# A change to a kernel

A Trainium2 kernel in raw Bass. Each change is traced through the code before it is run; then its result is given, and at the end why.

## The inputs

The reference program's inputs, by name, type and shape:

~~~text
x: float32 [625, 512]
src: int32 [20625]
dst: int32 [20625]
edge_type_2: int32 [20625]
L0_gnn_basis1: float32 [30, 512, 512]
L0_gnn_att1: float32 [2, 30]
L0_gnn_gate_w1: float32 [2, 512, 1]
L0_gnn_root1: float32 [512, 512]
L0_gnn_bias1: float32 [512]
L0_gnn_basis2: float32 [30, 512, 512]
L0_gnn_att2: float32 [2, 30]
L0_gnn_gate_w2: float32 [2, 512, 1]
L0_gnn_root2: float32 [512, 512]
L0_gnn_bias2: float32 [512]
L0_mix_W_qkv: float32 [512, 1536]
L0_mix_W_out: float32 [512, 512]
L0_mix_b_out: float32 [512]
L0_ffn_Wr: float32 [512, 8]
L0_ffn_br: float32 [8]
L0_ffn_W1: float32 [8, 512, 512]
L0_ffn_b1: float32 [8, 512]
L0_ffn_W2: float32 [8, 512, 512]
L0_ffn_b2: float32 [8, 512]
L1_gnn_W1: float32 [512, 128]
L1_gnn_b1: float32 [128]
L1_gnn_a1s: float32 [128]
L1_gnn_a1d: float32 [128]
L1_gnn_Wsk1: float32 [512, 128]
L1_gnn_bsk1: float32 [128]
L1_gnn_g1: float32 [128]
L1_gnn_be1: float32 [128]
L1_gnn_Wh1: float32 [16, 128, 512]
L1_gnn_bh1: float32 [16, 512]
L1_gnn_Wh2: float32 [16, 512, 128]
L1_gnn_bh2: float32 [16, 128]
L1_gnn_Wsk2: float32 [128, 1024]
L1_gnn_bsk2: float32 [1024]
L1_gnn_W2: float32 [128, 1024]
L1_gnn_b2: float32 [1024]
L1_gnn_a2s: float32 [1024]
L1_gnn_a2d: float32 [1024]
L1_gnn_g2: float32 [1024]
L1_gnn_be2: float32 [1024]
L1_gnn_Wsk3: float32 [1024, 512]
L1_gnn_bsk3: float32 [512]
L1_gnn_W3: float32 [1024, 512]
L1_gnn_b3: float32 [512]
L1_gnn_a3s: float32 [512]
L1_gnn_a3d: float32 [512]
L1_gnn_g3: float32 [512]
L1_gnn_be3: float32 [512]
L1_mix_Wq: float32 [512, 512]
L1_mix_Wkv: float32 [1024, 512]
L1_ffn_Wg: float32 [512, 8]
L1_ffn_W1: float32 [8, 512, 128]
L1_ffn_b1: float32 [8, 128]
L1_ffn_W2: float32 [8, 128, 512]
L1_ffn_b2: float32 [8, 512]
~~~

## The kernel

This version passes the check below. Parts that the changes do not touch are left out, as marked.

~~~python
from contextlib import ExitStack
import concourse.bass as bass
from concourse import mybir
ALU = mybir.AluOpType
ACT = mybir.ActivationFunctionType
AX_X = mybir.AxisListType.X
F32 = mybir.dt.float32
FR = mybir.dt.float32r
F16 = mybir.dt.float16
I32 = mybir.dt.int32
U32 = mybir.dt.uint32
P = 125
# ... lines 13 to 44 left out
    def wait_ge(self, sem, value):
        if self.have.get(id(sem), 0) < value:
            self.have[id(sem)] = value
            self.eng.wait_ge(sem, value)
class Tally:
    def __init__(self, sem):
        self.sem, self.n = sem, 0
# ... lines 52 to 56 left out
        self.slot, self.sem, self.full, self.free, self.read = slot, sem, full, free, read
class Slots:
    def __init__(self, sems, tallies):
        self.sems, self.tallies = sems, tallies
        self.n, self.free, self.at, self.held, self.uses = [0] * 4, [[], [], [], []], 0, set(), {}
    def take(self, key, *who, incs=1, slot=None, keep=False):
        i = slot
        if i is None:
            while self.at in self.held:
                self.at = (self.at + 1) % 4
            i = self.at
            self.at = (i + 1) % 4
# ... lines 69 to 78 left out
def build(nc, A, out):
    ctx = ExitStack()
    with ctx:
        def sb(name, shape, dt=F32):
            return ctx.enter_context(nc.sbuf_tensor(name, shape, dt))
        def sem(name):
            return ctx.enter_context(nc.semaphore(name))
        PS = ctx.enter_context(nc.psum_tensor("PS", [128, 4096], F32))
# ... lines 87 to 114 left out
        eb1 = sb("eb1", [128, 8])
        eps = sb("eps", [128, 1])
        wa = sb("wa", [128, 2, 8])
        flags = sm[0:1, 0:3, :, :].rearrange("p k c e -> p (k c e)").rearrange("p (b g) -> p b g", b=NT)
        met = sb("met", [1, NS])
        imet = sb("imet", [1, NS], I32)
        ioff = sb("ioff", [1, 8], I32)
        pfx = sb("pfx", [128, 2, 12])
        imore = sb("imore", [128, 4, MORE], I32)
        key = sb("key", [128, NT])
        zf = sb("zf", [1, 2])
        zt = sb("zt", [128, 1])
        iz = sb("iz", [1, 1], I32)
        gidx = sb("gidx", [128, NT], U32)
        gint, gnum = sb("gint", [128, 2, NT], I32), sb("gnum", [128, 4, NT])
        y_dram = nc.dram_tensor("y_dram", (1025, 512), F32, kind="Internal").ap()
        arena = (nc.sbuf_base + 63) // 64 * 64
        sb("slab", [128, 48320 + 16])
        AR = nc.alloc_sbuf_tensor_at("AR", [128, 48320], F32, offset=arena)
        def fr(name, off, *dims, p=128):
            return nc.alloc_sbuf_tensor_at(name, [p, *dims], FR, offset=arena + 4 * off)
        def f32(v):
            return v.bitcast(F32)
        def ar(off, *dims, p=128):
            n = 1
            for d in dims:
                n *= d
            v = AR[0:p, off:off + n]
            if len(dims) == 1:
                return v
            names = "abcdefgh"[:len(dims)]
            return v.rearrange("p (%s) -> p %s" % (" ".join(names), " ".join(names)),
                               **{k: d for k, d in zip(names, dims)})
        def sl(i, a, b, p=128):
            return PS[0:p, i * 1024 + a:i * 1024 + b]
        def cols(c):
            return slice(c * P, (c + 1) * P)
        def runs(v, r):
            v = v.rearrange("p (a h i) -> p a h i", h=2, i=16)
            return v[:, :, ::-1, :] if r else v
        def wide(f, o):
            for a, b in WIDE:
                ins = f(o, a, b)
            return ins
        oXN, oXT, oG, oZ, oW1, oW2, oR2, oRING, oA, oOT, oB = (
            0, 2560, 5120, 10240, 15440, 19536, 23632, 25680, 31824, 33872, 40496)
        oD = (42048, 45184)
        oWH, oW1C, oSG, oXA, oBV, oPT, oTM, oE = 31824, 40016, 40016, 41284, 15440, 22112, 25304, 28432
        XN = ar(oXN, NT, 512)
        XT = ar(oXT, 4, N)
        Dp = [ar(o, NT, NP) for o in oD]
        D0, D1 = (d[:, :, 0:N] for d in Dp)
        Di = Dp[1].bitcast(I32)[:, :, 0:N]
        Dr = [fr("Dr%d" % i, oD[i], NT, NP) for i in range(2)]
        GXh = fr("GXh", oG, 2, NT, 512, p=P)
        GXl = [fr("GXl%d" % i, o, 2, NT, 512, p=P) for i, o in enumerate((oOT, oRING))]
        ZT = ar(oZ, 2, 4, N)
        W = [ar(oW1, 2, 4, 512), ar(oW2, 2, 4, 512)]
        Am = ar(oA, 2, 18, 48)
        amask, att = ar(oW2, 18, 16), ar(oW2 + 512, 18, 2, 2)
        ring = ar(oR2, 5, 3, 512)
        ei = ar(oOT, 3, EP).bitcast(I32)
        ef = ar(oB + 1024, 3, EP, p=P)
        ge_ = ar(oOT + 512, NT + 1, EP, p=P)
        ind = ar(oOT + 1536, NT, EP, p=P)
        nsrc = ar(oA + 1728, EP, p=P)
        sums = [ar(oOT + o, NT, NP, p=P) for o in (3136, 0)]
        oh = [(oG if k < 8 else oG + 5120) + 640 * (k % 8) for k in range(16)]
        def oh_src(g, t):
            return ar(oh[g % 2 * 8 + t - SEGS[g][0]], 320, p=P).bitcast(F16)
        def oh_dst(g, t):
            return ar(oh[g % 2 * 8 + t - SEGS[g][0]] + 320, 320, p=P).bitcast(F16)
        def by_act(g):
            u, v = SEGS[g]
            return range(u, min(u + BY_ACT, v))
        def by_dve(g):
            return range(by_act(g).stop, SEGS[g][1])
        low = ar(oG + 7 * 640, 320, p=1).bitcast(F16)
        bias1, bias1r = ar(oB, 512, p=33), fr("bias1r", oB + 1024, 512, p=33)
        gw = [ar(oB, 2, 512), ar(oB - 374, 2, 512)]
        bias2, bias_out = ar(oB + 512, 512, p=P), ar(oB, 512, p=P)
        R1, R1e = ar(oA, 4, 512), ar(oZ + 2552, 4, 512)
        R2 = ar(oR2, 4, 512)
        Wqkv = ar(oRING, 4, 1536)
        WO = ar(oW1 + 2048, 4, 512)
        OT = ar(oOT + 3750, 4, N)
        CB = PS[:, 3584:4096]
        bank = [PS[0:P, 512 * c:512 * c + 512] for c in range(4)]
        d_x, d_cst, d_iota, d_edge, d_att, d_gw0, d_gw1 = (sem("d_" + n) for n in ("x", "cst", "iota", "edge", "att", "gw0", "gw1"))
        d_bias, d_bias2, d_bout, d_route, d_head, d_r1e, d_r1, d_r2 = (
            sem("d_" + n) for n in ("bias", "bias2", "bout", "route", "head", "r1e", "r1", "r2"))
        d_wqkv, d_wo, d_fb2, d_wc1, d_wc2, d_mq, d_mkv = (sem("d_" + n) for n in ("wqkv", "wo", "fb2", "wc1", "wc2", "mq", "mkv"))
        d_gat, d_a1, d_bb1, d_w2, d_bb2, d_w3, d_bb3, d_ew1, d_ew2, d_eb2 = (
            sem("d_" + n) for n in ("gat", "a1", "bb1", "w2", "bb2", "w3", "bb3", "ew1", "ew2", "eb2"))
        d_ring = [sem("d_ring%d" % i) for i in range(5)]
        d_e1 = [sem("d_e1_%d" % i) for i in range(4)]
        d_e2 = [sem("d_e2_%d" % i) for i in range(4)]
        d_wh = [sem("d_wh%d" % i) for i in range(4)]
        d_out, d_zero, d_back = sem("d_out"), sem("d_zero"), sem("d_back")
        d_rows = [sem("d_rows%d" % q) for q in range(4)]
        gidx_ready, x_gath = sem("gidx_ready"), sem("x_gath")
        pool_const, pool_mix, pool_c, pool_xl, pool_xs, pool_wl = (
            sem("pool_" + n) for n in ("const", "mix", "c", "xl", "xs", "wl"))
        pe_full = [sem("pe_full%d" % i) for i in range(4)]
        combo_done, seg_done = sem("combo_done"), sem("seg_done")
        bh_full, by_full, back_done, rows_done = (sem(n) for n in ("bh_full", "by_full", "back_done", "rows_done"))
        act_read, dve_read = sem("act_read"), sem("dve_read")
        act_step, dve_step, pool_step = sem("act_step"), sem("dve_step"), sem("pool_step")
        ln_var, ln_sd, xn_ready = sem("ln_var"), sem("ln_sd"), sem("xn_ready")
        flags_ready, am_ready, nsrc_ready, dst_ready, src_dve, src_act, w_ready = (
            sem(n) for n in ("flags_ready", "am_ready", "nsrc_ready", "dst_ready", "src_dve", "src_act", "w_ready"))
        k_ready, flush_done, d_added, d_kept, many_ready, iz_ready = (
            sem(n) for n in ("k_ready", "flush_done", "d_added", "d_kept", "many_ready", "iz_ready"))
        gxh_ready, gxl_ready, dr_ready = sem("gxh_ready"), sem("gxl_ready"), sem("dr_ready")
        phi_min, phi_exp, mix_den, mn_ready = sem("phi_min"), sem("phi_exp"), sem("mix_den"), sem("mn_ready")
        lg_full, l0_read, lg_read, soft_exp, soft_in, pfx_ready, off_ready, dgk_ready = (
            sem(n) for n in ("lg_full", "l0_read", "lg_read", "soft_exp", "soft_in", "pfx_ready", "off_ready", "dgk_ready"))
        mt_ready, xh_ready = sem("mt_ready"), sem("xh_ready")
        sel_ready, pt_ready, h1_ready, yh_ready, yl_ready, fbh_ready, fbl_ready, more_ready = (
            sem(n) for n in ("sel_ready", "pt_ready", "h1_ready", "yh_ready", "yl_ready", "fbh_ready", "fbl_ready", "more_ready"))
        x_ffn, wab_ready, sc_ready, num_exp, num_ready, x_mix = (
            sem(n) for n in ("x_ffn", "wab_ready", "sc_ready", "num_exp", "num_ready", "x_mix"))
        gl_ready, gate_ready = sem("gl_ready"), sem("gate_ready")
        pool_x, nm_ready, brh_ready, br_ready = (sem(n) for n in ("pool_x", "nm_ready", "brh_ready", "br_ready"))
        row_score, gat_out, x1_hi, x1_split, wh_hi, hm_hi, hm_lo, acc_done, xa_ready = (
            sem(n) for n in ("row_score", "gat_out", "x1_hi", "x1_split", "wh_hi", "hm_hi", "hm_lo", "acc_done", "xa_ready"))
        top_ready, tp_ready, gelu_in, gelu_done, hs_sum, hs_hi, hs_lo, w2_hi, w2_lo = (
            sem(n) for n in ("top_ready", "tp_ready", "gelu_in", "gelu_done", "hs_sum", "hs_hi", "hs_lo", "w2_hi", "w2_lo"))
        psum = Slots(pe_full, {"act": Tally(act_read), "dve": Tally(dve_read)})
        qT = {0: ar(oOT, 4, N), 1: ar(oG, 4, N)}
        tb = {0: [ar(oOT + 2500 + 625 * i, 625) for i in range(2)], 1: [ar(oG + 2500 + 625 * i, 625) for i in range(2)]}
        KV = {0: ar(oRING + 5120, 4, 128), 1: ar(oG + 3750, 4, 128)}
        KS = {0: ar(oRING + 5632, 4, 128), 1: ar(oG + 4262, 4, 128)}
        kr = {0: ar(5060, NT, 512), 1: ar(oZ, NT, 512)}
        vr = {0: ar(7620, NT, 4, 130), 1: ar(oZ + 2560, NT, 4, 130)}
        Wq1, Wkv1 = ar(oWH + 2048, 4, 512), ar(oWH + 4096, 4, 1024)
        Wq = {0: Wqkv[:, :, 0:512], 1: Wq1}
        Wkv = {0: Wqkv[:, :, 512:1536], 1: Wkv1}
        d_q, d_kv = {0: d_wqkv, 1: d_mq}, {0: d_wqkv, 1: d_mkv}
        exp_off = [oW1, oRING, oG, oW2]
        EXP1 = [ar(o, 4, 512) for o in exp_off]
        EXP2 = [ar(o + 2048, 4, 512) for o in exp_off]
        fb2 = ar(oB + 1024, 512, p=8)
        XH, XL = fr("XH", oG, NT, 512, p=P), fr("XL", oG + 2560, NT, 512, p=P)
        M, EM = sm[0:P, 5, :, :], sm[0:P, 4, :, :]
        G = pfx[0:P, 1, 4:12]
        dgk = ar(4096, NT, P, p=P)
        co, mo, mo8, mkey, mexp, fbm, fbt = (ar(4728 + o, *d) for o, *d in (
            (0, 2, 8), (16, 3, 32), (112, 2, 8), (128, MORE), (132, MORE), (136, MORE, 4), (152, 4, 8)))
        Sel = [fr("Sel%d" % c, (23632, 24264, 24896, 29776, 30408)[c], NP, p=P) for c in range(NT)]
        PTx = [fr("PTx%d" % q, oR2 + 632 * q, N) for q in range(2)]
        XS = ar(0, 4, 768)
        h1 = [ar(3072 + 512 * q, 4, 128) for q in range(2)]
        yh, yl = ([fr("y%s%d" % (x, q), oZ + 1024 * q + 512 * i, 512) for q in range(2)] for i, x in enumerate("hl"))
        ybuf = [ar(29776 + 512 * q, 512) for q in range(4)]
        GT = ar(35920, NT, 512, p=P)
        krow = ar(oZ + 2560, N)
        MT, fbh, fbl = (fr(n, oZ + o, w, p=8) for n, o, w in (("MT", 3200, N), ("fbh", 3832, 512), ("fbl", 4344, 512)))
# ... lines 273 to 285 left out
        wab = ar(31640, 128)
        scr = {1: E[:, 0, 0:128], 2: ar(oZ, 1024), 3: E[:, 0, 0:512]}
        x1r, x1T, acc = ar(oXN + 640, NT, 128), ar(oXN + 1280, 1, N), ar(oXN + 1920, 625)
        W2C = ar(oXT, 2048)
        x1h, x1l = fr("x1h", oPT, NP), fr("x1l", oPT + 632, NP)
        HMh = [fr("HMh%d" % i, (oTM, oG)[i], 4, NP) for i in range(2)]
        HMl = [fr("HMl%d" % i, (oTM, oG)[i] + 4 * NP, 4, NP) for i in range(2)]
        tmp = [ar(o, NP) for o in (oPT + 1264, oPT + 1904, oTM + 8 * NP, oTM + 8 * NP + 640)]
        wsp = [[fr("wh%s%d" % (x, q), oZ + 1024 + 1024 * (2 * q + i), 1024) for i, x in enumerate("hl")] for q in range(2)]
        wh1 = [ar(oWH + 2048 * s, 2, 512) for s in range(4)]
        wh2 = [ar(oWH + 2048 * s + 1024, 2, 4, 128) for s in range(4)]
        sg = [ar(oSG + 640 * i, 625) for i in range(2)]
        x1a = ar(oXA, N)
        W3C = ar(oWH, 2, 8, 512)
        x2r, x2T = ar(oZ, NT, 1024), ar(oG, 8, N)
        h3r, x3r = ar(oZ, NT, 512), ar(oZ + 2560, NT, 512)
        EW1, EW2, eb2 = ar(oRING, 4, 8, 128), ar(oWH, 8, 512), ar(oXT, 512, p=40)
        EW2h, EW2l = ([fr("EW2%s%d" % (x, e), o + 512 * e, 512) for e in range(8)] for x, o in (("h", oD[0]), ("l", oWH)))
        XT2 = ar(oBV, 4, N)
        dsc = ar(oTM + 2500, NT, P, p=P)
        dg = ar(oG, 2, NT, P, p=P)
        TP = [ar(oG + 1250 + 625 * i, 625) for i in range(2)]
        GB = [ar(oG + 2500 + 625 * i, 625) for i in range(4)]
        HSh, HSl = ([fr("HS%s%d" % (x, e), o + 632 * e, N) for e in range(8)] for x, o in (("h", oZ), ("l", oWH + 4096)))
        block = ctx.enter_context(nc.Block())
        @block.tensor
        def _(te):
            pe = Waits(te)
            def slot(u):
                for s, v in u.free:
                    pe.wait_ge(s, v)
            def read(u):
                for s, v in u.read:
                    pe.wait_ge(s, v)
            def chain(o, pairs, start=True, stop=True):
                for i, (l, r) in enumerate(pairs):
                    ins = te.matmul(o, l, r, start=start and i == 0, stop=stop and i == len(pairs) - 1)
                return ins
            def chain2(i, pairs):
                for a, b in WIDE:
                    ins = chain(sl(i, a, b), [(l, r[:, a:b]) for l, r in pairs])
                return ins
            def keep_on(key, n, i):
                u = psum.take(key, slot=i)
                slot(u)
                for _ in range(n):
                    ins = te.matmul(sl(i, 0, 512, P), zer[0:P, 0:P], zer[0:P, :], start=True, stop=True)
                ins.then_inc(u.sem, 1)
            def turn(key, c, src, nk, who, k0=0, slot_=None):
                u = psum.take(key, who, slot=slot_)
                slot(u)
                for k in range(nk):
                    ins = te.transpose(sl(u.slot, k * P, (k + 1) * P), src[0:P, c, (k0 + k) * 128:(k0 + k + 1) * 128],
                                       ident[0:P, 0:P])
                ins.then_inc(u.sem, 1)
            def combos(n, a=0, b=len(PARTS)):
                l = n // 8
                pe.wait_ge(w_ready, n)
                for m, (c, j) in list(enumerate(PARTS))[a:b]:
                    at = ORDER.index(c)
                    pe.wait_ge(d_ring[at // 3], 16 * (n + 1))
                    quarter = [k for k, part in enumerate(PARTS) if part[1] == j]
                    ins = te.matmul(CB[32 * j:32 * j + 32, :], Am[:, l, m, 16 * (n % 2):16 * (n % 2) + 32],
                                    ring[:, at // 3, at % 3, :], start=m == quarter[0], stop=m == quarter[-1])
                    if m in FREES:
                        ins.then_inc(combo_done, 1)
            psum.held.add(3)
            pe.wait_ge(am_ready, 6)
            combos(0)
            pe.wait_ge(pool_const, 1)
            pe.wait_ge(flags_ready, 1)
            for i, (b0, b1) in enumerate(((0, 3), (3, 5))):
                u = psum.take(("cnt", i), "dve")
                slot(u)
                te.matmul(sl(u.slot, 0, (b1 - b0) * EP, 1), ones[0:P, 0:1],
                          ind[:, b0:b1, :].rearrange("p b t -> p (b t)"), start=True, stop=True).then_inc(u.sem, 1)
            pe.wait_ge(d_cst, 16)
            for c in range(NT):
                pe.wait_ge(xn_ready, LN_X + c + 1)
                turn(("xt", 0, c), c, XN, 4, "dve" if c % 2 else "act")
            combos(1)
            for f in psum.free:
                for s, v in f:
                    pe.wait_ge(s, v)
            regs = [ctx.enter_context(te.register("blk%d" % b)) for b in range(NT)]
            meets = [ctx.enter_context(te.register("met%d" % i)) for i in range(2)]
            pe.wait_ge(flags_ready, 2)
            te.reg_load(meets[0], imet[0:1, 0:1])
            for g, (u, v) in enumerate(SEGS):
                first, last = g % PER == 0, g % PER == PER - 1 or g == NS - 1
                for b in range(NT):
                    te.reg_alu(regs[b], meets[g % 2], 1 << b, ALU.bitwise_and)
                if first:
                    for k in range(7):
                        if g:
                            pe.wait_ge(flush_done, NT * (g // PER - 1) + min(NT, (512 * k + 511) // N + 1))
                        te.matmul(PS[0:P, k * 512:(k + 1) * 512], low[0:1, 0:P], low[0:1, 128:640],
                                  start=True, stop=False, skip_group_check=True)
                pe.wait_ge(dst_ready, v)
                pe.wait_ge(src_dve, sum(len(by_dve(i)) for i in range(g + 1)))
                pe.wait_ge(src_act, sum(len(by_act(i)) for i in range(g + 1)))
                for b in range(NT):
                    with te.If_ne(regs[b], 0):
                        for t in range(u, v):
                            for blk, p0, p1 in PIECES:
                                if blk == b:
                                    te.matmul(PS[0:P, p0:p1], oh_dst(g, t)[:, cols(b)], oh_src(g, t)[:, p0 - b * N:p1 - b * N],
                                              start=False, stop=False, skip_group_check=True)
                te.matmul(PS[0:P, 0:8], zer[0:P, 0:P], zer[0:P, 0:8], start=False, stop=True,
                          skip_group_check=True).then_inc(seg_done, 1)
                if g < NS - 1:
                    te.reg_load(meets[(g + 1) % 2], imet[0:1, g + 1:g + 2])
                if AFTER[g]:
                    combos(AFTER[g])
            def root1(c, o):
                for k in range(4):
                    te.matmul(o, XT[:, k, cols(c)], (R1e if c < 4 else R1)[:, k, :], start=k == 0, stop=False)
            def root2(c, o):
                for k in range(4):
                    te.matmul(o, XT[:, k, cols(c)], R2[:, k, :], start=k == 0, stop=False)
            psum.free = [[(flush_done, NT * FLUSHES)] for _ in range(3)] + [[(flush_done, NT * FLUSHES), (w_ready, 16)]]
            psum.held.update((0, 1))
            combos(14, 0, 6)
            pe.wait_ge(d_r1e, 16)
            for s, v in psum.free[0]:
                pe.wait_ge(s, v)
            root1(0, bank[0])
            combos(14, 6, 12)
            root1(1, bank[1])
            combos(14, 12)
            root1(2, bank[2])
            u = psum.take("many", "dve", slot=2)
            slot(u)
            pe.wait_ge(many_ready, 1)
            te.matmul(sl(u.slot, 0, 10, 1), ones[0:P, 0:1], sm[0:P, 3, 0:2, 0:5], start=True, stop=True).then_inc(u.sem, 1)
            combos(15, 0, 6)
            root1(3, bank[3])
            combos(15, 6)
            psum.held.discard(3)
            exact = ctx.enter_context(te.register("exact"))
            pe.wait_ge(iz_ready, 1)
            te.reg_load(exact, iz[0:1, 0:1])
            def z_unit(lay, r, kc):
                u = psum.take(("z", lay, r, kc), "dve" if kc % 2 else "act")
                slot(u)
                for fast in (True, False):
                    with te.If_ne(exact, 0) if fast else te.Else():
                        for a, b in ((0, 314), (314, NP)):
                            for d in range(NT):
                                for x in (GXh, GXl[lay]):
                                    w = x[0:P, r, d, kc * 128:kc * 128 + 128]
                                    o = sl(u.slot, 198 + a, 198 + b)
                                    z = dict(start=d == 0 and x is GXh, stop=d == NT - 1 and x is not GXh)
                                    if fast:
                                        ins = te.matmul(o, w, Dr[r][0:P, d, a:b], **z)
                                    else:
                                        ins = te.matmul(o, f32(w), Dp[r][0:P, d, a:b], **z)
                        ins.then_inc(u.sem, 1)
            for r in range(2):
                pe.wait_ge(gxl_ready, NT * (r + 1))
                pe.wait_ge(dr_ready, NT * (r + 1))
                for kc in range(4):
                    z_unit(0, r, kc)
            def mix_q(L, m, XT):
                u = psum.take(("q", L, m), "dve")
                slot(u)
                chain2(u.slot, [(Wq[L][:, k, m * 128:(m + 1) * 128], XT[:, k, :]) for k in range(4)]).then_inc(u.sem, 1)
            def mix_kv(L, c, XT):
                u = psum.take(("kv", L, c), "act", "dve")
                slot(u)
                for j in range(2):
                    ins = chain(sl(u.slot, 512 * j, 512 * j + 512, P),
                                [(XT[:, k, cols(c)], Wkv[L][:, k, 512 * j:512 * j + 512]) for k in range(4)])
                ins.then_inc(u.sem, 1)
            def mix_sum(L, h):
                u = psum.take(("KV", L, h), "dve", incs=2)
                slot(u)
                for m in (2 * h, 2 * h + 1):
                    o = m % 2 * 512
                    chain(sl(u.slot, o, o + 129), [(kr[L][0:P, c, m * 128:(m + 1) * 128], vr[L][0:P, c, m, 0:129])
                                                   for c in range(NT)]).then_inc(u.sem, 1)
            def mix_out(m):
                d = psum.take(("den", m), "dve")
                slot(d)
                chain2(d.slot, [(KS[0][:, m, :], qT[0][:, m, :])]).then_inc(d.sem, 1)
                u = psum.take(("num", m), "dve")
                slot(u)
                chain2(u.slot, [(KV[0][:, m, :], qT[0][:, m, :])]).then_inc(u.sem, 1)
            def layer1(c):
                u = psum.take(("l1", c), "act", slot=c // 2 if c < 4 else None)
                o = bank[c] if c < 4 else sl(u.slot, 0, 512, P)
                if c == 4:
                    slot(u)
                    pe.wait_ge(d_r1, 16)
                    root1(c, o)
# ... lines 481 to 512 left out
            root2(0, bank[0])
            turn1(4)
            for c in (1, 2, 3):
                read(psum["xt", 1, c])
                read(psum["l1", c])
                root2(c, bank[c])
# ... lines 519 to 540 left out
            for c in range(NT):
                u = psum.take(("l2", c), "dve", slot=c // 2 if c < 4 else None, keep=c in (1, 3))
                o = bank[c] if c < 4 else sl(u.slot, 0, 512, P)
# ... lines 544 to 602 left out
            def up(r, at):
# ... lines 604 to 606 left out
                for f in range(4):
                    ins = chain(BH[:, f * 128:(f + 1) * 128],
                                [(EXP1[r % 4][:, k, f * 128:(f + 1) * 128], XS[:, k, bass.ds(at, 128)]) for k in range(4)])
# ... lines 610 to 674 left out
            psum.at = 3
# ... lines 676 to 809 left out
            def a2(c, at):
                read(psum["y2", c])
                if c > 1:
                    for s, v in psum.free[at]:
                        pe.wait_ge(s, v)
                for j in range(2):
                    js = slice(512 * j, 512 * j + 512)
                    own = [(x1a[:, cols(c)], W2C[:, 1024 + 512 * j:1536 + 512 * j])] if c > 1 else []
                    ins = chain(sl(at, 512 * j, 512 * j + 512, P), own
                                + [(yT2[:, cols(c)], W2C[:, js]), (onesr[0:34, 0:P], bb2r[:, js])], start=c > 1)
                ins.then_inc(psum.sems[at], 1)
            def a2_out(c, at):
                psum.take(("a2", c), "act", slot=at)
            def turn4(c, at):
                u = psum.take(("xt", 5, c), "act", "act", incs=2, slot=at)
# ... lines 825 to 831 left out
            def rows3(c, at):
                u = psum.take(("h3", c), "act", slot=at)
# ... lines 834 to 868 left out
            psum.at = 3
# ... lines 870 to 966 left out
        def _(ve):
# ... lines 968 to 1068 left out
                turned(("xt", 0, c), c, 4, XT)
            def ends(g):
                if g > 1:
                    dv.wait_ge(seg_done, g - 1)
                for t in range(*SEGS[g]):
                    ve.tensor_scalar(oh_dst(g, t)[:, 0:N], iota[0:P, 0:N], ef[:, 1, t:t + 1], ef[:, 2, t:t + 1],
                                     ALU.is_equal, ALU.mult).then_inc(dst_ready, 1)
                for t in by_dve(g):
                    ve.tensor_scalar(oh_src(g, t)[:, 0:N], iota[0:P, 0:N], ef[:, 0, t:t + 1], None,
                                     ALU.is_ge).then_inc(src_dve, 1)
            def combo_in(k):
                l, kc = k // 8, k % 8 // 2
                dv.wait_ge(combo_done, 5 * (k + 1))
                dv.wait_ge(w_ready, k)
                for r in range(2):
                    ins = ve.scalar_tensor_tensor(out=W[l][:, r, kc, :], in0=CB, scalar=halves[1 - r], in1=W[l][:, r, kc, :],
                                                  op0=ALU.mult, op1=ALU.add)
                ins.then_inc(w_ready, 1)
            dv.wait_ge(d_iota, 16)
            ends(0)
            ends(1)
            for z, o in enumerate((OFF0, OFF1)):
                before = step(ve.memset(sums[z][:, :, 0:1], -FLUSHES * o))
            def columns(b):
                for z, d in enumerate((D0, D1)):
                    dv.wait_ge(d_added, 2 * NT * (FLUSHES - 1) + 2 * b + z + 1)
                    ve.tensor_tensor_reduce(out=d[0:P, b, :], in0=sums[z][:, b, 1:NP], in1=sums[z][:, b, 0:N], scale=1.0,
                                            scalar=-3e38, op0=ALU.subtract, op1=ALU.max,
                                            accum_out=sm[0:P, 2, z, b:b + 1]).then_inc(d_kept, 1)
            def added(f, b):
                dv.wait_ge(flush_done, NT * f + b + 1)
                for z, v in enumerate((D0[0:P, b, :], Di[0:P, b, :])):
                    o = sums[z][:, b, 1:NP]
                    if f == 0:
                        ve.tensor_copy(o, v).then_inc(d_added, 1)
                        continue
                    dv.wait_ge(d_added, 2 * NT * (f - 1) + 2 * b + z + 1)
                    ve.tensor_tensor(o, o, v, ALU.add).then_inc(d_added, 1)
            combo_in(1)
            dv.wait_ge(*before)
            f = 0
            for g in range(NS):
                if g and AFTER[g - 1] and AFTER[g - 1] % 2:
                    combo_in(AFTER[g - 1])
                if g % PER == PER - 1 or g == NS - 1:
                    for b in range(NT):
                        dv.wait_ge(k_ready, NT * f + min(b + 2, NT))
                        ve.scalar_tensor_tensor(out=D0[0:P, b, :], in0=Di[0:P, b, :], scalar=-KEY,
                                                in1=PS[0:P, b * N:(b + 1) * N], op0=ALU.mult, op1=ALU.add).then_inc(flush_done, 1)
                    f += 1
                if g + 2 < NS:
                    ends(g + 2)
                if g < NT:
                    dv.wait_ge(d_gw0, 16)
                    dv.wait_ge(xn_ready, LN_X + g + 1)
                    gate_rows(0, g, lambda r: sums[0][:, 0, 1:513])
                if f and g % PER < NT:
                    added(f - 1, g % PER)
            for b in range(NT):
                added(FLUSHES - 1, b)
                if b == 2:
                    combo_in(13)
            for b in range(NT):
                columns(b)
            dv.wait_ge(d_kept, 2 * NT)
            ve.tensor_scalar(sm[0:P, 3, 0:2, 0:5], sm[0:P, 2, 0:2, 0:5], 4096.0, None, ALU.is_gt).then_inc(many_ready, 1)
            def gx_low(lay, r, c, k):
                h, l = (x[0:P, r, c, :] for x in (GXh, GXl[lay]))
                dv.wait_ge(gxh_ready, k)
                x, h = XN[0:P, c, :], f32(h)
                if r == 0:
                    ins = ve.scalar_tensor_tensor(out=l, in0=x, scalar=gate[0:P, c, r:r + 1], in1=h, op0=ALU.mult, op1=ALU.subtract)
                else:
                    x, h, l = (runs(v, 0) for v in (x, h, l))
                    for i in range(2):
                        ins = ve.scalar_tensor_tensor(out=l[:, :, i, :], in0=x[:, :, 1 - i, :], scalar=gate[0:P, c, r:r + 1],
                                                      in1=h[:, :, i, :], op0=ALU.mult, op1=ALU.subtract)
                ins.then_inc(gxl_ready, 1)
            i = full("many")
            ve.tensor_reduce(zf[0:1, 0:1], sl(i, 0, 10, 1), AX_X, ALU.add).then_inc(dve_read, 1)
            read(psum["many"])
            t = step(ve.tensor_scalar(zf[0:1, 1:2], zf[0:1, 0:1], 0.0, None, ALU.is_equal))
            dv.wait_ge(*t)
            ve.tensor_copy(iz[:, :], zf[0:1, 1:2]).then_inc(iz_ready, 1)
            for c in range(NT):
                gx_low(0, 0, c, c + 1)
            combo_in(15)
            for c in range(NT):
                gx_low(0, 1, c, NT + c + 1)
            bias_low(bias1r[32:33, :], bias1[32:33, :], 1)
            def z_out(lay, r, kc):
                i = full(("z", lay, r, kc))
                ve.tensor_copy(ZT[:, r, kc, :], sl(i, 198, 198 + N)).then_inc(dve_read, 1)
            for r in range(2):
                for kc in (1, 3):
                    z_out(0, r, kc)
            phis = Tally(phi_min)
            def phi(o, i, t):
                ve.tensor_scalar(t, i, 0.0, None, ALU.min).then_inc(phi_min, 1)
                dv.wait_ge(phi_exp, phis.next()[1])
                ve.scalar_tensor_tensor(out=o, in0=i, scalar=0.0, in1=t, op0=ALU.max, op1=ALU.add).then_inc(dve_read, 1)
            def mix_q(L, m):
                i = full(("q", L, m))
                if m > 1:
                    read(psum["q", L, m - 2])
                phi(qT[L][:, m, :], sl(i, 0, N), tb[L][m % 2])
            def mix_kv(L, c):
                i = full(("kv", L, c))
                if c > 1:
                    read(psum["kv", L, c - 2])
                else:
                    read(psum["q", L, 2 + c])
                phi(kr[L][0:P, c, :], sl(i, 0, 512, P), tb[L][c % 2][0:P, 0:512])
            def mix_sum(L, h):
                u = psum["KV", L, h]
                for m in (2 * h, 2 * h + 1):
                    dv.wait_ge(u.sem, u.full - 1 + m % 2)
                    o = sl(u.slot, m % 2 * 512, m % 2 * 512 + 129)
                    ve.tensor_copy(KV[L][0:64, m, 0:64], o[0:64, 0:64])
                    ve.tensor_copy(KV[L][64:128, m, 64:128], o[64:128, 64:128])
# ... lines 1189 to 1256 left out
            for c in range(NT):
                i = full(("l2", c))
                o = bank[c] if c < 4 else sl(i, 0, 512, P)
# ... lines 1260 to 1328 left out
            def further():
                has, at = (mo[:, k, :].rearrange("p (e m) -> p e m", e=8) for k in range(2))
                t = step(ve.tensor_tensor(has, co[:, 0, :].unsqueeze(2).to_broadcast([128, 8, 4]), more_at, ALU.is_gt))
                dv.wait_ge(*t)
                t = step(ve.tensor_tensor(at, co[:, 1, :].unsqueeze(2).to_broadcast([128, 8, 4]), more_at, ALU.add))
# ... lines 1334 to 1640 left out
        def _(se):
# ... lines 1642 to 1673 left out
            def combo_out(k):
                l, kc = k // 8, k % 8 // 2
                ac.wait_ge(d_cst, 16)
                ac.wait_ge(combo_done, 5 * (k + 1))
# ... lines 1678 to 1685 left out
            for g in range(NS):
                if g % PER == PER - 1 or g == NS - 1:
                    ac.wait_ge(seg_done, g + 1)
                    if g == NS - 1:
                        se.dma_start(R1e, A["L0_gnn_root1"].rearrange("(k p) n -> p k n", p=128)).then_inc(d_r1e, 16)
# ... lines 1691 to 1746 left out
            def layer1(c):
                i = full(("l1", c))
                o = bank[c] if c < 4 else sl(i, 0, 512, P)
# ... lines 1750 to 2016 left out
            full(("z", 0, 1, 3))
            ge.memset(vr[0][0:P, :, :, 128:129], 1.0).then_inc(pool_mix, 1)
            full(("kv", 0, 4))
            ge.memset(KV[0], 0.0).then_inc(pool_mix, 1)
            po.wait_ge(d_bias2, 16)
            for c in range(NT):
                ge.tensor_tensor(X[0:P, c, :], X[0:P, c, :], bias2, ALU.add).then_inc(pool_x, 1)
            po.wait_ge(d_bout, 16)
            for c in range(NT):
                po.wait_ge(pool_x, c + 1)
                ge.tensor_tensor(X[0:P, c, :], X[0:P, c, :], bias_out, ALU.add).then_inc(pool_x, 1)
            full(("z", 1, 1, 3))
            for b in range(NT):
                ge.tensor_tensor(C[0:P, b, :], f32(Dr[0][0:P, b, 0:N]), f32(Dr[1][0:P, b, 0:N]), ALU.add).then_inc(pool_c, 1)
                po.wait_ge(pool_c, 2 * b + 1)
                ge.tensor_tensor(C[0:P, b, cols(b)], C[0:P, b, cols(b)], ident[0:P, 0:P], ALU.add).then_inc(pool_c, 1)
            for c in range(NT):
                po.wait_ge(xh_ready, c + 1)
                ge.tensor_tensor(XL[:, c, :], XN[0:P, c, :], f32(XH[:, c, :]), ALU.subtract).then_inc(pool_xl, 1)
            po.wait_ge(lg_full, NT)
            po.wait_ge(pool_xl, NT)
            ge.memset(XS[:, :, N:768], 0.0).then_inc(pool_xs, 1)
            po.wait_ge(gidx_ready, 1)
            for q in range(4):
                po.wait_ge(d_rows[q], 32)
            po.wait_ge(d_zero, 16)
            for c in range(NT):
                ge.indirect_dma_start(GT[:, c, :], None, y_dram[:, :],
                                      bass.IndirectOffsetOnAxis(ap=gidx[0:P, c:c + 1], axis=0)).then_inc(d_back, 16)
            po.wait_ge(rows_done, NT)
            ge.memset(vr[1][0:P, :, :, 128:129], 1.0).then_inc(pool_mix, 1)
            full(("kv", 1, 4))
            ge.memset(KV[1], 0.0).then_inc(pool_mix, 1)
            n = 0
            for h, k in [(0, 0)] + [x for h in range(16) for x in ([(h + 1, 0)] if h < 15 else []) + [(h, 1)]]:
                n += 1
                g, q = h // 2, h % 2
                po.wait_ge(wh_hi, n)
                v = wh2[g % 4][:, q, :, :].rearrange("p k n -> p (k n)") if k else wh1[g % 4][:, q, :]
                hi, lo = wsp[q]
                ks = slice(512 * k, 512 * k + 512)
                ge.tensor_tensor(lo[:, ks], v, f32(hi[:, ks]), ALU.subtract).then_inc(pool_wl, 1)
            for e in range(8):
                po.wait_ge(w2_hi, e + 1)
                ge.tensor_tensor(EW2l[e][:, :], EW2[:, e, :], f32(EW2h[e][:, :]), ALU.subtract).then_inc(w2_lo, 1)
        @block.sync
        def _(ye):
            sp = Waits(ye)
            def full(key):
                u = psum[key]
                sp.wait_ge(u.sem, u.full)
            def kp(v):
                return v.rearrange("(k p) n -> p k n", p=128)
            def row(v):
                return v.rearrange("(a n) -> a n", a=1)
            ye.dma_start(amask, A["c_amask"]).then_inc(d_att, 16)
            ye.dma_start(att, A["att"]).then_inc(d_att, 16)
            ye.dma_start(ei, A["edges"]).then_inc(d_edge, 16)
            ye.dma_start(iota[:, :], A["c_iota"]).then_inc(d_iota, 16)
            def load_basis(n):
                r = n % 5
                if n > 4:
                    sp.wait_ge(combo_done, n - 4)
                ye.dma_start(ring[:, r, :, :], A["basis"][n]).then_inc(d_ring[r], 16)
            ye.dma_start(X[:, :, :], A["x"].rearrange("c p f -> p c f")).then_inc(d_x, 16)
            ye.dma_start(cst[:, :], A["c_cst"]).then_inc(d_cst, 16)
            for n in range(5):
                load_basis(n)
            def load_gates(lay, d):
                ye.dma_start(gw[lay][0:P, :, :].rearrange("p r i -> p (r i)"), A["gate_w"][lay:lay + 1, :].to_broadcast([P, 1024])).then_inc(d, 16)
            load_gates(0, d_gw0)
            for n in range(5, 80):
                load_basis(n)
                if n == 40:
                    sp.wait_ge(gl_ready, NT)
                    ye.dma_start(bias1, A["bias1"]).then_inc(d_bias, 16)
                    ye.dma_start(bias2, row(A["L0_gnn_bias2"]).to_broadcast([P, 512])).then_inc(d_bias2, 16)
            sp.wait_ge(combo_done, 80)
            ye.dma_start(Wqkv, kp(A["L0_mix_W_qkv"])).then_inc(d_wqkv, 16)
            ye.dma_start(R1, kp(A["L0_gnn_root1"])).then_inc(d_r1, 16)
            ye.dma_start(R2, kp(A["L0_gnn_root2"])).then_inc(d_r2, 16)
            ye.dma_start(wr[:, :, :], kp(A["L0_ffn_Wr"])).then_inc(d_route, 16)
            ye.dma_start(brr[:, :], row(A["L0_ffn_br"])).then_inc(d_route, 16)
            ye.dma_start(fb1[:, :, :], A["fb1"]).then_inc(d_route, 16)
            ye.dma_start(wg[:, :, :], kp(A["L1_ffn_Wg"])).then_inc(d_head, 16)
            ye.dma_start(bh1[:, :, :], A["bh1"]).then_inc(d_head, 16)
            ye.dma_start(bh2[:, :], A["bh2"]).then_inc(d_head, 16)
            ye.dma_start(eb1[:, :], A["eb1"]).then_inc(d_head, 16)
            ye.dma_start(gbe[:, :, :], A["gbe"]).then_inc(d_head, 16)
            sp.wait_ge(br_ready, 1)
            sp.wait_ge(pool_x, NT)
            load_gates(1, d_gw1)
            full(("l1", 4))
            ye.dma_start(WO, kp(A["L0_mix_W_out"])).then_inc(d_wo, 16)
            sp.wait_ge(gl_ready, 2 * NT)
            ye.dma_start(bias_out, row(A["L0_mix_b_out"]).to_broadcast([P, 512])).then_inc(d_bout, 16)
            ye.dma_start(fb2, A["L0_ffn_b2"]).then_inc(d_fb2, 16)
            def load_expert(r):
                ye.dma_start(EXP1[r % 4], kp(A["L0_ffn_W1"][r])).then_inc(d_e1[r % 4], 16)
                ye.dma_start(EXP2[r % 4], kp(A["L0_ffn_W2"][r])).then_inc(d_e2[r % 4], 16)
            def load_more(i):
                ye.reg_load(flag, imore[0:1, 0, i:i + 1])
                with ye.If_ne(flag, 0):
                    e = ye.value_load(imore[0:1, 3, i:i + 1], min_val=0, max_val=7)
                    ye.dma_start(EXP1[i], kp(A["L0_ffn_W1"][bass.ds(e, 1), :, :].rearrange("o k n -> (o k) n"))).then_inc(d_e1[i], 16)
                    ye.dma_start(EXP2[i], kp(A["L0_ffn_W2"][bass.ds(e, 1), :, :].rearrange("o k n -> (o k) n"))).then_inc(d_e2[i], 16)
            full(("z", 1, 1, 3))
            load_expert(1)
            full(("l2", 4))
            load_expert(0)
            load_expert(3)
            ye.dma_start(WC[:, 0, :, :], kp(A["L1_gnn_W1"])).then_inc(d_wc1, 16)
            ye.dma_start(WC[:, 1, :, :], kp(A["L1_gnn_Wsk1"])).then_inc(d_wc2, 16)
            ye.dma_start(Wq1, kp(A["WqT"])).then_inc(d_mq, 16)
            full(("xs", 3))
            load_expert(2)
            sp.wait_ge(pool_const, 1)
            ye.dma_start(y_dram[1024:1025, :].rearrange("a (b n) -> (a b) n", b=2),
                         zer[0:2, :].bitcast(F32)).then_inc(d_zero, 16)
            flag = ctx.enter_context(ye.register("more_sp"))
            for r in range(8):
                sp.wait_ge(by_full, r + 1)
                if r < 4:
                    load_expert(r + 4)
                else:
                    sp.wait_ge(more_ready, 1)
                    load_more(r - 4)
                sp.wait_ge(yl_ready, r + 1)
                ye.dma_start(y_dram[128 * r:128 * r + 128, :], ybuf[r % 4]).then_inc(d_rows[r % 4], 16)
            def load_heads(g):
                s = g % 4
                ye.dma_start(wh1[s], A["L1_gnn_Wh1"][2 * g:2 * g + 2].rearrange("h p n -> p h n")).then_inc(d_wh[s], 16)
# ... lines 2149 to 2151 left out
            sp.wait_ge(x_gath, NT)
            ye.dma_start(Wkv1, kp(A["WkvT"])).then_inc(d_mkv, 16)
            sp.wait_ge(by_full, ROUNDS)
            sp.wait_ge(xn_ready, LN_F + 1)
# ... lines 2156 to 2167 left out
            for g in range(4, 8):
                sp.wait_ge(pool_wl, 2 * (2 * (g - 4) + 1) + 3)
                load_heads(g)
            sp.wait_ge(acc_done, 16)
# ... lines 2172 to 2182 left out
            for c in range(NT):
                for s, v in psum["out", c].read:
                    sp.wait_ge(s, v)
# ... lines 2186 to 2193 left out
def kernel(**inputs):
# ... lines 2195 to 2207 left out
    a["basis"] = np.stack([g["L0_gnn_basis1"], g["L0_gnn_basis2"]])[:, :, group].transpose(0, 2, 3, 1, 4).reshape(
# ... lines 2209 to 2243 left out
~~~

## The check

Each version is built for the chip and then run in the instruction-level simulator with its race detector on. The run must end, and the outputs must be finite and agree with the reference within bounds. A version can fail by a data race, a semaphore race, a deadlock, NaN or inf, wrong values, a read of memory that it has not written, or a refusal by the build. The simulator fills memory that was never written with NaN and refuses most reads of bytes that still belong to an earlier tile.

## Change 1, to the kernel above

~~~diff
--- before.py
+++ after.py
@@ -172,7 +172,7 @@
         W = [ar(oW1, 2, 4, 512), ar(oW2, 2, 4, 512)]
         Am = ar(oA, 2, 18, 48)
         amask, att = ar(oW2, 18, 16), ar(oW2 + 512, 18, 2, 2)
-        ring = ar(oR2, 5, 3, 512)
+        ring = [ar(oR2 + 1536 * i, 3, 512) for i in range(5)] + [ar(oZ + 1536 * i, 3, 512) for i in range(2)]
         ei = ar(oOT, 3, EP).bitcast(I32)
         ef = ar(oB + 1024, 3, EP, p=P)
         ge_ = ar(oOT + 512, NT + 1, EP, p=P)
@@ -193,7 +193,7 @@
         bias1, bias1r = ar(oB, 512, p=33), fr("bias1r", oB + 1024, 512, p=33)
         gw = [ar(oB, 2, 512), ar(oB - 374, 2, 512)]
         bias2, bias_out = ar(oB + 512, 512, p=P), ar(oB, 512, p=P)
-        R1, R1e = ar(oA, 4, 512), ar(oZ + 2552, 4, 512)
+        R1, R1e = ar(oA, 4, 512), ar(oZ + 3152, 4, 512)
         R2 = ar(oR2, 4, 512)
         Wqkv = ar(oRING, 4, 1536)
         WO = ar(oW1 + 2048, 4, 512)
@@ -206,7 +206,7 @@
         d_wqkv, d_wo, d_fb2, d_wc1, d_wc2, d_mq, d_mkv = (sem("d_" + n) for n in ("wqkv", "wo", "fb2", "wc1", "wc2", "mq", "mkv"))
         d_gat, d_a1, d_bb1, d_w2, d_bb2, d_w3, d_bb3, d_ew1, d_ew2, d_eb2 = (
             sem("d_" + n) for n in ("gat", "a1", "bb1", "w2", "bb2", "w3", "bb3", "ew1", "ew2", "eb2"))
-        d_ring = [sem("d_ring%d" % i) for i in range(5)]
+        d_ring = [sem("d_ring%d" % i) for i in range(7)]
         d_e1 = [sem("d_e1_%d" % i) for i in range(4)]
         d_e2 = [sem("d_e2_%d" % i) for i in range(4)]
         d_wh = [sem("d_wh%d" % i) for i in range(4)]
@@ -343,10 +343,11 @@
                 pe.wait_ge(w_ready, n)
                 for m, (c, j) in list(enumerate(PARTS))[a:b]:
                     at = ORDER.index(c)
-                    pe.wait_ge(d_ring[at // 3], 16 * (n + 1))
+                    t = 5 * n + at // 3
+                    pe.wait_ge(d_ring[t % 7], 16 * (t // 7 + 1))
                     quarter = [k for k, part in enumerate(PARTS) if part[1] == j]
                     ins = te.matmul(CB[32 * j:32 * j + 32, :], Am[:, l, m, 16 * (n % 2):16 * (n % 2) + 32],
-                                    ring[:, at // 3, at % 3, :], start=m == quarter[0], stop=m == quarter[-1])
+                                    ring[t % 7][:, at % 3, :], start=m == quarter[0], stop=m == quarter[-1])
                     if m in FREES:
                         ins.then_inc(combo_done, 1)
             psum.held.add(3)
@@ -2074,18 +2075,18 @@
             ye.dma_start(ei, A["edges"]).then_inc(d_edge, 16)
             ye.dma_start(iota[:, :], A["c_iota"]).then_inc(d_iota, 16)
             def load_basis(n):
-                r = n % 5
-                if n > 4:
-                    sp.wait_ge(combo_done, n - 4)
-                ye.dma_start(ring[:, r, :, :], A["basis"][n]).then_inc(d_ring[r], 16)
+                r = n % 7
+                if n > 6:
+                    sp.wait_ge(combo_done, n - 6)
+                ye.dma_start(ring[r], A["basis"][n]).then_inc(d_ring[r], 16)
             ye.dma_start(X[:, :, :], A["x"].rearrange("c p f -> p c f")).then_inc(d_x, 16)
             ye.dma_start(cst[:, :], A["c_cst"]).then_inc(d_cst, 16)
-            for n in range(5):
+            for n in range(7):
                 load_basis(n)
             def load_gates(lay, d):
                 ye.dma_start(gw[lay][0:P, :, :].rearrange("p r i -> p (r i)"), A["gate_w"][lay:lay + 1, :].to_broadcast([P, 1024])).then_inc(d, 16)
             load_gates(0, d_gw0)
-            for n in range(5, 80):
+            for n in range(7, 80):
                 load_basis(n)
                 if n == 40:
                     sp.wait_ge(gl_ready, NT)
~~~

### Trace

1. The diff, hunk by hunk:
- `ring` turns from one [128, 5, 3, 512] view at oR2 into seven [128, 3, 512] views: five at oR2 + 1536·i and two at oZ + 1536·i.
- `R1e` moves from oZ + 2552 to oZ + 3152.
- `d_ring` grows from 5 to 7 semaphores.
- `combos` numbers basis tiles t = 5n + at//3, waits on `d_ring[t % 7]` for 16·(t//7 + 1) and reads `ring[t % 7][:, at % 3, :]`.
- `load_basis` uses r = n % 7, waits `combo_done` ≥ n − 6 for n > 6, and issues seven loads up front.

2. Addresses, in fp32 words of the slab. oR2 = 23632, so slots 0 to 4 span 23632 to 31312, the same bytes as before. oZ = 10240, so slot 5 is 10240–11776 and slot 6 is 11776–13312. `R1e` is 4·512 = 2048 words at 13392–15440 and ends exactly at oW1 = 15440. The slab size is unchanged, so no space sum is needed. Each view is a unit-step run inside its partition, legal for a DMA target and for a matmul moving operand of 512 columns.

3. Does the new count of loads and waits agree? Trip n = 0: tiles 0 to 4, slots 0 to 4, waits of 16. Trip n = 1: tiles 5 to 9, slots 5, 6, 0, 1, 2, with waits 16, 16, 32, 32, 32. Trip n = 8: tiles 40 to 44, slots 5, 6, 0, 1, 2; 40//7 = 5 and 42//7 = 6, so waits 96, 96, 112, 112, 112. Trip n = 15: tiles 75 to 79, slots 5, 6, 0, 1, 2; 75//7 = 10 gives 176 and 77//7 = 11 gives 192. The loads to slot 5 are 5, 12, ..., 75, eleven of them, so 176 is reached. The counts hold.

4. Can a load overwrite a ring tile still in use by the PE? Load 7 takes slot 0 and waits `combo_done` ≥ 1. That semaphore rises at `if m in FREES`, five per combination as `dv.wait_ge(combo_done, 5 * (k + 1))` confirms, so the first rise frees tile 0. In general load n reuses tile n − 7, which is free at n − 6. Load 79 waits 73, freeing tile 72. The order of FREES against tiles is in lines left out, but the same pairing served the five-slot ring (tile n − 5 at n − 4). Two loads on one semaphore are never in flight together, since the second waits for a matmul that waited for the first in full. This closes at `sp.wait_ge(combo_done, n - 6)`.

5. Deadlock: does sync with seven early loads wait on something that needs it? Loads 0 to 6 carry no wait, and every later wait is looser than the old one by two tiles. Nothing new can block.

6. Who else holds words 10240–13312 during the basis loads? `oh = [(oG if k < 8 else oG + 5120) + 640 * (k % 8) ...]` with oG = 5120 places k = 8 to 15 at 10240 + 640·(k − 8). That base is oZ itself. `oh_src(g, t)` and `oh_dst(g, t)` index `oh[g % 2 * 8 + t - SEGS[g][0]]`, so each odd segment starts at k = 8. Its first tile has its source one-hot at 10240–10560 and its destination one-hot at 10560–10880, all inside slot 5. The second tile, if there is one, is at 11280 − 400 = 10880, also in slot 5; a fourth at 12160 would lie in slot 6.

7. Is there an order between these one-hots and the basis loads? Take g = 1. The DVE writes them in `ends(1)`: `ve.tensor_scalar(oh_dst(g, t)[:, 0:N], ...)`. Inside, `if g > 1` skips the `seg_done` wait, and just before stand `dv.wait_ge(d_iota, 16)` and `ends(0)`. No wait on `d_ring[5]` or `combo_done` is there. Sync issues load 5 to words 10240–11776 near the start, after `X` and `cst`. The `d_iota` increment comes from an earlier DMA on that queue, so it says nothing of load 5, which is issued after it.

8. Could an earlier DVE wait cover load 5 indirectly? The last printed DVE work before is `turned(("xt", 0, c), ...)`, which waits for PE transposes. On the PE those follow `combos(0)`, which waits on slots 0 to 4 only, and precede `combos(1)`, the first reader of slot 5. So passing the transposes says nothing of `d_ring[5]`. DVE lines 968 to 1068 are left out and might hold another wait, so the load-against-write pair alone rests partly on them; the next pair rests on less.

9. Read against write: `combos(1)` on the PE reads `ring[5]` for tile 5 after `pe.wait_ge(w_ready, 1)` and `d_ring[5]` ≥ 16. The DVE executes `ends(1)` before its own `combo_in(1)`, whose `dv.wait_ge(combo_done, 10)` is the first printed wait that follows that matmul. The PE in turn waits for `dst_ready` only later, in the segment loop, after `combos(1)`. So the matmul reads and the DVE's one-hot writes of 10560 and up are unordered in both directions. A hidden earlier DVE wait for all of `combos(1)` would have to precede even the definition of `combo_in`.

10. A middle trip: load 12 also goes to slot 5 once `combo_done` ≥ 6, that is, during `combos(1)`. Segment 1's matmuls read `oh_dst(1, t)` and `oh_src(1, t)` in those bytes later in the loop, and load 12 waits for no `seg_done`. It can land before, amid or after the DVE and ACT writes of segment 1, so again nothing orders them. The ACT half, `by_act`, writes source one-hots in the same range; its lines are left out. Later odd segments meet loads 19, 26 and on in the same way. Values would be spoiled too: basis floats read as fp16 one-hots, or one-hots read as basis.

11. `R1e`: its load follows `ac.wait_ge(seg_done, g + 1)` at g = NS − 1, so the one-hots are dead, and 13392 is above slot 6's end of 13312. `ZT` writes over it and over slots 5 and 6 follow the `z` units, which the PE issues after `combos(15)` and the four `root1` calls. That neighbour is sound.

12. Forecast: ring arithmetic, semaphore counts and the new `R1e` place hold. Slots 5 and 6 lie on the odd segments' one-hot buffers, with unordered DMA writes, PE reads and DVE writes from segment 1 on. The race detector should meet that overlap before any output can be compared, so a data race ranks above the wrong values that the same overlap would give.

Verdict before the run: it fails with a data race (chance of passing: 3 in 100).

### Result

The version failed with a data race.

~~~text
RaceCondition: Single-core race (core 0)
WRITE(AR_49) without proper synchronization with prior op WRITE(AR_49) that updates d_ring5 to 16, but this WRITE only waited on d_ring5 >= 0. The prior op is SDMA packets on HWDGE queue of SP (qSPDynamicHW) engines 0,1,2,3,4,5,6,7,8,9,10,11,12,13,14,15 (#11 on engine 0).
Prior Instruction I-10416 :  SP DMACopy out=[dt.float32@AR_49_set+10240:[[48320, 128], [1, 1536]]] in=[dt.float32@in_basis_set+983040:[[1536, 128], [1, 1536]]] queue=qSPDynamicHW mode=Copy oob_is_err=True cce_op=AluOpType.bypass single_packet=False ant_dge_precooked=True  update:S[d_ring5]+=16
Current Instruction I-7120 : DVE TensorScalarPtr out=[dt.float16@AR_49_set+21120:[[96640, 125], [1, 625]]] in=[dt.float16@iota_set:[[640, 125], [1, 625]], dt.float32@AR_49_set+41695:[[48320, 125], [1, 1]], dt.float32@AR_49_set+41863:[[48320, 125], [1, 1]]] op0=AluOpType.is_equal reverse0=False op1=AluOpType.mult reverse1=False apply_transpose=False is_tensor_scalar_addr=False is_scalar_tensor_tensor=False is_tensor_tensor_scan=False negate_second_output=False  update:S[dst_ready]++1
~~~

## Trying a fix

Steps 6 and 7 found it: load 5's `d_ring5` write at word 10240 meets `oh_dst(1, 7)` at half-word 21120, word 10560. One repair is to use unoccupied bytes. `W[1]` above `amask` and `att` likely is, until combination 8; after tile 41 the five old slots must suffice.

~~~diff
--- before.py
+++ after.py
@@ -173,5 +173,7 @@
         Am = ar(oA, 2, 18, 48)
         amask, att = ar(oW2, 18, 16), ar(oW2 + 512, 18, 2, 2)
-        ring = [ar(oR2 + 1536 * i, 3, 512) for i in range(5)] + [ar(oZ + 1536 * i, 3, 512) for i in range(2)]
+        ring = [ar(oR2 + 1536 * i, 3, 512) for i in range(5)] + [ar(oW2 + 1024 + 1536 * i, 3, 512) for i in range(2)]
+        def ring_at(t):
+            return (t % 7, t // 7) if t < 42 else ((t - 42) % 5, 6 + (t - 42) // 5)
         ei = ar(oOT, 3, EP).bitcast(I32)
         ef = ar(oB + 1024, 3, EP, p=P)
@@ -344,9 +346,9 @@
                 for m, (c, j) in list(enumerate(PARTS))[a:b]:
                     at = ORDER.index(c)
-                    t = 5 * n + at // 3
-                    pe.wait_ge(d_ring[t % 7], 16 * (t // 7 + 1))
+                    r, use = ring_at(5 * n + at // 3)
+                    pe.wait_ge(d_ring[r], 16 * (use + 1))
                     quarter = [k for k, part in enumerate(PARTS) if part[1] == j]
                     ins = te.matmul(CB[32 * j:32 * j + 32, :], Am[:, l, m, 16 * (n % 2):16 * (n % 2) + 32],
-                                    ring[t % 7][:, at % 3, :], start=m == quarter[0], stop=m == quarter[-1])
+                                    ring[r][:, at % 3, :], start=m == quarter[0], stop=m == quarter[-1])
                     if m in FREES:
                         ins.then_inc(combo_done, 1)
@@ -2076,7 +2078,7 @@
             ye.dma_start(iota[:, :], A["c_iota"]).then_inc(d_iota, 16)
             def load_basis(n):
-                r = n % 7
+                r = ring_at(n)[0]
                 if n > 6:
-                    sp.wait_ge(combo_done, n - 6)
+                    sp.wait_ge(combo_done, n - 6 if n < 47 else n - 4)
                 ye.dma_start(ring[r], A["basis"][n]).then_inc(d_ring[r], 16)
             ye.dma_start(X[:, :, :], A["x"].rearrange("c p f -> p c f")).then_inc(d_x, 16)
~~~

Slots 5 and 6 now span words 20560 to 23632, above `att`'s end at 20120. Their last tiles, 40 and 41, are read before `combo_done` reaches 45, for which `combo_out(8)` waits. Tile 42 is the seventh load of slot 0; from tile 47 the predecessor is five back, freed at n − 4. The main risk is a left-out early writer of `oW2`, such as scratch or clearing of `W[1]`. Chance of passing: 79 in 100.

The patched version passed the check.

The pass bears out the fault and its cure: slots 5 and 6 left the one-hot words. Seven tiles of look-ahead remain up to load 46 and five from load 47, so part of the change is given up. That `W[1]` lies unused early was a guess at left-out lines. "after tile 41 the five old slots must suffice" is too strict: by `kc = k % 8 // 2`, slot 6 stays free until combination 10. The patched version was not run on a chip.

## Why change 1 failed

The rule comes from the message and the Trainium skill's page on DMA: overlapping writes need an order, and only a DMA's full completion count shows that its data has landed.

Before the change, the five-slot ring at 23632 to 31312 shared no word with the one-hots, so `ends(1)` needed no wait on a basis load.

A chip would be exposed to harm: by the code, a late load replaces one-hots, and early one-hots replace basis tile 5 before `combos(1)` reads it.

The trace in hindsight. The forecast was right. Step 6 decided it by the address and step 7 by the missing wait.

Step 8 left open a hidden DVE wait in lines 968 to 1068; the result settles that no wait on `d_ring5` covered the write. Step 4's FREES order and the ACT half in step 10 rested on left-out lines. The patched version's pass agrees with step 4, and with step 11, whose `R1e` place it keeps.

The further pairs of steps 9 and 10, `combos(1)` against the one-hots and load 12 against segment 1, follow from the printed lines but were not reported. The patched version has neither, as its slots 5 and 6 lie at 20560 to 23632.

To carry over. When a ring gains slots at a hand-computed arena offset, list every other view over those words during the ring's lifetime, including ones based on another name (here `oG + 5120` equals `oZ`), and find what orders each pair in which at least one side writes.
